# A change to a kernel

A Trainium2 kernel in raw Bass. Each change is traced through the code before it is run; then its result is given, and at the end why.

## The inputs

From the reference program:

~~~python
kernel_name = 'mk_audio_tower_d2_tok_audfeat1024_r4_413e8f'
~~~

The reference program's inputs, by name, type and shape:

~~~text
x: float32 [8, 128, 256]
L0_tok_W: float32 [256, 128]
L0_tok_b: float32 [256]
L0_attn_Wq: float32 [256, 256]
L0_attn_Wk: float32 [256, 256]
L0_attn_Wv: float32 [256, 256]
L0_attn_Wo: float32 [256, 256]
L0_attn_bo: float32 [256]
L0_ffn_gate_w: float32 [8, 256]
L0_ffn_gate_b: float32 [8]
L0_ffn_w1: float32 [8, 256, 1024]
L0_ffn_b1: float32 [8, 1024]
L0_ffn_w2: float32 [8, 1024, 256]
L0_ffn_b2: float32 [8, 256]
L1_attn_ln_gamma: float32 [256]
L1_attn_ln_beta: float32 [256]
L1_attn_Wq: float32 [256, 256]
L1_attn_bq: float32 [256]
L1_attn_Wk: float32 [256, 256]
L1_attn_bk: float32 [256]
L1_attn_Wv: float32 [256, 256]
L1_attn_bv: float32 [256]
L1_attn_Wo: float32 [256, 256]
L1_attn_bo: float32 [256]
L1_attn_mu: float32 [1, 1, 1, 1]
L1_ffn_weight: float32 [256, 256]
L1_ffn_bias: float32 [256]
~~~

## The kernel

This version passes the check below. Parts that the changes do not touch are left out, as marked.

~~~python
from contextlib import ExitStack
import concourse.bass as bass
from concourse import mybir
F32 = mybir.dt.float32
BF16 = mybir.dt.bfloat16
I32 = mybir.dt.int32
U32 = mybir.dt.uint32
U8 = mybir.dt.uint8
ALU = mybir.AluOpType
ACT = mybir.ActivationFunctionType
AX = mybir.AxisListType.X
P = 128
B, C_IN, T = 8, 128, 256
D, HEADS = 256, 16
DH = D // HEADS
QT = T // P
TILES = B * QT
TOKENS = TILES * P
DC = D // P
EXPERTS, HID = 8, 1024
HC = HID // P
TOPK = 2
PAIRS = HEADS // 2
MOE_TILES = (TOKENS * TOPK + EXPERTS * (P - 1)) // P
SLOTS = MOE_TILES * P
LN_EPS = 1e-5
# ... lines 27 to 37 left out
ROWS = SLOTS6 * DH
SHIFT_ROW = ROWS
Q_SLOTS = ((0, 1, 2), (3, 4), (5,))
K_SLOTS = ((0, 3, 5), (1, 4), (2,))
HALVES = HEADS // 2
def wait(eng, sem, count):
    if not (isinstance(count, int) and count <= 0):
        eng.wait_ge(sem, count)
def stages(batch, first, last):
    return not isinstance(batch, int) or first <= batch <= last
# ... lines 48 to 52 left out
def one(index):
    return bass.ds(index, 1)
def tower_kernel(nc, a, out):
    with ExitStack() as ctx:
# ... lines 57 to 67 left out
        w1T = sb("w1T", [P, 4, DC, D], F32)
# ... lines 69 to 72 left out
        bv1 = sb("bv1", [P, D], F32)
        bo1 = sb("bo1", [P, D], F32)
        ffn_b = sb("ffn_b", [P, D], F32)
        cols = sb("cols", [P, 4, DC], F32)
        neg_mu = sb("neg_mu", [P, 1], F32)
        ones_row = sb("ones_row", [1, P], F32)
        onesb = sb("onesb", [P, P], BF16)
        before = sb("before", [P, P], BF16)
# ... lines 81 to 86 left out
        gates = sb("gates", [P, TILES, TOPK], F32)
        pos = sb("pos", [P, TOPK, TILES], I32)
        ypos = sb("ypos", [P, TOPK, QT], I32)
# ... lines 90 to 140 left out
        wraw = carve([9, DC, D], F32, 4)
# ... lines 142 to 155 left out
        qkp = [carve([3, DC, T], BF16, 2) for _ in range(2)]
        qkr = [carve([DC, T], F32, 4) for _ in range(2)]
        stackq = carve([2, HEADS, T], BF16, 2)
        stackk = carve([2, HEADS, T], BF16, 2)
        vaug = carve([2, QT, HEADS, 32], F32, 4)
# ... lines 161 to 163 left out
        mT = carve([T], BF16, 2)
# ... lines 165 to 177 left out
        first = carve([2, PAIRS, 2, 512], F32, 4)
        second = carve([4, 2, 512], F32, 4)
        stackq1 = carve([2, HEADS, T], BF16, 2)
        stackk1 = carve([2, HEADS, T], BF16, 2)
        n_y = w0T[:, 0:TOPK]
# ... lines 183 to 186 left out
        n_xT = carve([DC, T], F32, 4)
        n_qkp = [carve([3, DC, T], BF16, 2) for _ in range(2)]
        n_qkr = [carve([DC, T], F32, 4) for _ in range(2)]
        n_vaug = carve([2, QT, HEADS, 32], F32, 4)
# ... lines 191 to 193 left out
        n_oT = carve([DC, T], F32, 4)
        n_gate = carve([QT, TOPK], F32, 4)
# ... lines 196 to 200 left out
        amax = carve([2, QT], F32, 4)
# ... lines 202 to 217 left out
        psum = ctx.enter_context(nc.psum_tensor("psum", [P, 8, 512], F32))
# ... lines 219 to 221 left out
        misc = [psum[:, 6, :], psum[:, 7, :]]
        turned = psum[:, 4:6, :]
        xg = nc.dram_tensor("xg", (EXPERTS * CAP, D), F32, kind="Internal").ap()
        yg = nc.dram_tensor("yg", (SLOTS, D), F32, kind="Internal").ap()
# ... lines 226 to 243 left out
        y_in = [sem(f"y_in{u}") for u in range(2)]
        S = {n: sem(n) for n in names}
        x_in = [sem(f"x_in{u}") for u in range(2)]
        LAST = B - 1
        def upto(eng, name, b, each=1):
            wait(eng, S[name], each * ((min(b, LAST) if isinstance(b, int) else b) + 1))
        def parity_count(k, u, d):
            return k + (u + d) // 2 + 1
# ... lines 252 to 256 left out
        def settled(eng):
            eng.sem_inc(S["settle"], 1)
        def batches(eng, iteration):
            for b in range(-2, 2):
                iteration(b, b % 2, b // 2)
            with eng.Fori(0, (B - 4) // 2) as it:
                for u in range(2):
                    iteration(it * 2 + (2 + u), u, it + 1)
            for b in range(B - 2, B + 2):
                iteration(b, b % 2, b // 2)
# ... lines 267 to 270 left out
        def load_tile(sp, i):
            r = sp.value_load(tile_row[0:1, i:i + 1], min_val=0, max_val=EXPERTS * CAP - P)
            sp.dma_start(xt_in[:, i % 2], xg[bass.ds(r, P), :]).then_inc(x_ld[i % 2], 16)
        def zero_tails(eng, experts):
            eng.wait_ge(S["set_done"], 1)
            eng.wait_ge(S["p_step"], 1)
            for e in experts:
                n = eng.value_load(cnt[0:1, e:e + 1], min_val=0, max_val=TOKENS)
                eng.dma_start(xg[bass.ds(n + e * CAP, P), :], zeros[:]).then_inc(S["zfill"], 16)
        TILE_E_STEP = 14
        LATE_LOADS = 16 * 16
        WT_STEPS = 10
        PLAN_STEPS = 19
        with nc.Block() as block:
            @block.sync
            def _(sp):
                def load_x(b, u, k):
                    wait(sp, S["scans_done"], 2 * (b - 1))
                    sp.dma_start(xin[:, u, :], a["x"][one(b), :, :].rearrange("o c t -> c (o t)")).then_inc(x_in[u], 16)
                def spread_row(dst, name, landed):
                    sp.dma_start(dst[:], row(a[name]).to_broadcast(list(dst.shape))).then_inc(landed, 16)
                load_x(0, 0, 0)
# ... lines 293 to 298 stand in the diff
                    sp.dma_start(wraw[:, 4 + i], a[name].rearrange("(j p) i -> p j i", p=P)).then_inc(S["w_in"], 16)
                sp.dma_start(graw[0:EXPERTS, :], a["L0_ffn_gate_w"]).then_inc(S["w_in"], 16)
                sp.dma_start(b1raw[0:EXPERTS, :], a["L0_ffn_b1"]).then_inc(S["w_in"], 16)
                for dst, name in ((bv1, "L1_attn_bv"), (bo1, "L1_attn_bo"), (ffn_b, "L1_ffn_bias")):
                    spread_row(dst, name, S["w_in"])
                with nc.allow_non_contiguous_dma(reason="256 scalars each, one per partition"):
                    for i, name in enumerate(["L1_attn_ln_gamma", "L1_attn_ln_beta", "L1_attn_bq", "L1_attn_bk"]):
                        if i < 2:
                            sp.dma_start(cols[:, i, :], a[name].rearrange("(j p) -> p j", p=P)).then_inc(S["w_in"], 16)
                            continue
                        for j in range(DC):
                            sp.dma_start(cols[:, i, j:j + 1], a[name][j * P:(j + 1) * P].rearrange("(h d o) -> d h o", h=HALVES, o=1)
                                         ).then_inc(S["w_in"], 16)
# ... lines 312 to 316 left out
                def spread(b, u, part, which, done, landed):
                    sp.wait_ge(done, b + 1)
                    if part == 0 and which == 0:
                        settled(sp)
                        wait(sp, S["st_mm"], PAIRS * (b - 1))
                    stack = (stackq, stackk)[which]
                    for slot in (Q_SLOTS, K_SLOTS)[which][part]:
                        sp.dma_start(stack[DH * slot:DH * (slot + 1), u].rearrange("d h t -> d (h t)"),
                                     qkp[which][:, part].rearrange("p j t -> p (j t)")).then_inc(landed, 16)
# ... lines 326 to 342 stand in the diff
                        load_w2(5)
                    if isinstance(b, int) and b == 1:
                        sp.wait_ge(S["wT_mm"], WT_STEPS)
# ... lines 346 to 351 stand in the diff
                zero_tails(sp, range(0, EXPERTS, 2))
                sp.wait_ge(S["p_step"], TILE_E_STEP)
# ... lines 354 to 360 left out
            def _(pool):
# ... lines 362 to 380 left out
                pool.affine_select(out=identb[:], in_=identb[:], compare_op=ALU.not_equal, fill=1.0, base=0,
                                   pattern=[[-1, P]], channel_multiplier=1).then_inc(S["consts"], 1)
                pool.affine_select(out=causal[:], in_=causal[:], compare_op=ALU.is_ge, fill=NEG, base=0,
                                   pattern=[[-1, P]], channel_multiplier=1).then_inc(S["consts"], 1)
                pool.memset(zeros[:], 0.0).then_inc(S["set_done"], 1)
# ... lines 386 to 391 stand in the diff
                    pool.tensor_scalar(veps[:, n, :], mv[:, n, :, 1], LN_EPS, None, ALU.add).then_inc(s_eps, 1)
                    pool.wait_ge(s_eps, b + 1)
                    pool.tensor_tensor(rstd[:, n, :], veps[:, n, :], half_exp[:], ALU.pow).then_inc(s_rstd, 1)
                def iteration(b, u, k):
# ... lines 396 to 406 left out
                    if stages(b - 2, 0, LAST):
                        pool.wait_ge(S["xslot_done"], b)
                        settled(pool)
                        for c in range(TOPK):
                            for q in range(QT):
                                pool.indirect_dma_start(
                                    out=xg, out_offset=bass.IndirectOffsetOnAxis(ap=xslot[:, c, q:q + 1], axis=0),
                                    in_=x2h[:, u, q, :], in_offset=None).then_inc(scat[u], 16)
                batches(pool, iteration)
                for u in range(2):
                    pool.wait_ge(scat[u], 16 + 16 * TOPK * QT * B // 2)
                pool.dma_start(w2s[:, EXPERTS - 1], a["L0_ffn_w2"][EXPERTS - 1].rearrange("(c p) n -> p c n", p=P)
# ... lines 419 to 426 stand in the diff
                    if n % 4 < 2:
                        src = src.rearrange("p k (h d) -> p k d h", h=HALVES)
                        w = w.rearrange("p k (d h) -> p k d h", h=HALVES)
                    act.wait_ge(S["wT_mm"], n + 2)
                    act.activation(w, src, ACT.Copy, scale=DH ** -0.5 if n % 4 == 0 else 1.0).then_inc(S["wT_done"], 1)
# ... lines 432 to 442 left out
                act.activation(tok_wT[:], misc[0][:, 0:D], ACT.Copy, scale=0.5).then_inc(S["wT_done"], 1)
                for n in range(4):
                    weight_copy(n)
# ... lines 446 to 451 stand in the diff
                        wait(act, S["v_mm"], b + 1)
                        act.copy(xT.rearrange("p c t -> p (c t)"), misc[1]).then_inc(S["xT_done"], 1)
                    if stages(b - 2, 0, LAST):
                        act.wait_ge(S["xt2_mm"], b - 1)
                        act.copy(x2T.rearrange("p c t -> p (c t)"), misc[0]).then_inc(S["xt2_done"], 1)
# ... lines 457 to 492 left out
                batches(act, iteration)
                zero_tails(act, range(1, EXPERTS, 2))
            @block.vector
# ... lines 496 to 502 stand in the diff
                                      ALU.subtract).then_inc(rest, 1)
                def split_last(b, which, second, last):
                    dve.wait_ge(second, b + 1)
                    dve.tensor_tensor(qkp[which][:, 2], qkr[which], qkp[which][:, 1], ALU.subtract).then_inc(last, 1)
                def statistics(b, n, s_stat, s_mv):
                    settled(dve)
                    for q in range(QT):
                        dve.bn_stats(bst[:, n, q, :], h[:, one(b * QT + q), :].rearrange("p o d -> p (o d)")).then_inc(s_stat, 1)
                    dve.wait_ge(s_stat, QT * (b + 1))
                    settled(dve)
                    for q in range(QT):
                        dve.bn_aggr(mv[:, n, q, :], bst[:, n, q, :]).then_inc(s_mv, 1)
# ... lines 515 to 525 left out
                def gate_logits(g):
# ... lines 527 to 531 left out
                    ins = dve.tensor_tensor(g_l[:], misc[1][:, 0:QT * EXPERTS].rearrange("p (q e) -> p q e", q=QT),
# ... lines 533 to 536 left out
                def choose_experts(g):
# ... lines 538 to 543 left out
                    for q in range(QT):
                        ins = dve.max(top[:, q, :], g_p[:, q, :])
                    link(g, ins)
                    settled(dve)
                    for q in range(QT):
                        ins = dve.max_index(topi[:, q, :], top[:, q, :], g_p[:, q, :])
# ... lines 550 to 556 left out
                def rank_tokens(g, u, before_it):
# ... lines 558 to 562 left out
                    for c in range(TOPK):
                        link(g, dve.tensor_tensor(sel[:, c], hot2[:, c], rk[:], ALU.mult))
                    link(g, dve.tensor_reduce(rk2[:], sel[:], AX, ALU.add))
                    dve.tensor_copy(rank[:, :, bass.ds(g * QT, QT)], rk2[:])
                    dve.wait_ge(scat[1 - u], before_it)
                    dve.scalar_tensor_tensor(out=xslot[:], in0=topf[:], scalar=float(CAP), in1=rk2[:], op0=ALU.mult,
# ... lines 569 to 577 stand in the diff
                            dve.wait_ge(S["sn_mm"], PAIRS * b + p + 1)
                            dve.tensor_reduce(mx[:, 2 * p:2 * p + 2, :],
                                              area3[p % 3][:, :, 0:3 * P].rearrange("p i (n k) -> p i n k", k=P),
                                              AX, ALU.max).then_inc(S["mx_done"], 1)
                        dve.wait_ge(S["mx_done"], PAIRS * (b + 1))
# ... lines 583 to 680 left out
            def _(pe):
# ... lines 682 to 709 left out
                def project_rows(bank, w, done):
                    for j in range(DC):
                        for c in range(DC):
                            mm = pe.matmul(bank[:, j * T:(j + 1) * T], w0T[:, w, c, j * P:(j + 1) * P], xT[:, c, :],
                                           start=(c == 0), stop=(c == DC - 1))
                    mm.then_inc(done, 1)
                def project_tokens(bank, x, w, done):
                    for q in range(QT):
                        for c in range(DC):
                            mm = pe.matmul(bank[:, q * D:(q + 1) * D], x[:, c, q * P:(q + 1) * P], w(c),
                                           start=(c == 0), stop=(c == DC - 1))
                    mm.then_inc(done, 1)
# ... lines 722 to 756 left out
                def weigh_values(b, u, g):
                    pe.wait_ge(S["exp_done"], PAIRS * b + 2 * g + 2)
                    if g == 0:
                        upto(pe, "v_done", b + 1)
                        wait(pe, S["on_done"], QT * b)
                    if g == 2:
                        wait(pe, S["oT_done"], b)
                    for kt in range(QT):
                        for i in range(4):
                            pr = probs[:, 2 * g + i // 2, i % 2]
                            dst = pv_out[32 * i:32 * i + 32, g]
                            mm = pe.matmul(dst if kt == 0 else dst[:, P:T], vaug[:, u, kt, head_of(4 * g + i), :],
                                           pr[:, 0:T] if kt == 0 else pr[:, T:T + P], start=(kt == 0), stop=(kt == 1))
                    mm.then_inc(S["pv_mm"], 1)
                def iteration(b, u, k):
# ... lines 772 to 777 left out
                    if stages(b + 1, 0, LAST):
                        pe.wait_ge(S["xh_done"], QT * (b + 2))
                        wait(pe, S["h1_done"], b - 1)
                        turn(misc[1], lambda q, c: xh[:, q, c * P:(c + 1) * P], S["xT_mm"])
                    if isinstance(b, int) and b == 0:
                        pe.wait_ge(S["wT_done"], WT_STEPS + 3)
                        pe.wait_ge(S["consts"], 15)
                        pe.wait_ge(S["ones_done"], 3)
                    if stages(b, 0, LAST):
                        scores_for_max(b, u)
                    if stages(b - 2, 0, LAST):
                        pe.wait_ge(S["xn_done"], QT * (b - 1))
                        wait(pe, S["xslot_done"], b - 1)
                        upto(pe, "h0_done", b + 1)
                        turn(misc[0], lambda q, c: x2h[:, u, q, c * P:(c + 1) * P], S["xt2_mm"])
# ... lines 793 to 879 left out
        with nc.Block() as block:
            @block.sync
            def _(sp):
                def iteration(i, u):
                    if i == 2:
                        sp.dma_start(w8, a["L1_ffn_weight"].rearrange("(j p) i -> p j i", p=P)).then_inc(S["w8_in"], 16)
                    v = 1 - u
                    if has(i + 3) and i + 3 >= 1:
                        wait(sp, S["tx_mm"], i + 2)
                        load_tile(sp, i + 3)
                        wait(sp, S["l1_hi"], i + 4 - W1_BUFS)
                        load_w1(sp, i + 3)
                    if has(i):
                        sp.wait_ge(S["y_ev"], i + 1)
                        sp.dma_start(yg[i * P:(i + 1) * P, :], yt[:, u]).then_inc(y_st[u], 16)
# ... lines 895 to 897 left out
            HALF = HC // 2
            @block.scalar
            def _(act):
                def iteration(i, u):
                    v = 1 - u
                    if has(i + 1):
# ... lines 904 to 906 left out
                        for c in range(HALF):
                            ins = act.activation(hidT[:, v, c, :], psum[:, 2 * v, c * P:(c + 1) * P], ACT.Relu,
                                                 bias=b1c[:, v, c:c + 1])
# ... lines 910 to 919 left out
            def _(dve):
# ... lines 921 to 950 left out
                def iteration(i, u):
                    v = 1 - u
                    if has(i + 1):
# ... lines 954 to 959 left out
                        for c in range(HALF, HC):
                            ins = dve.tensor_scalar(hidT[:, v, c, :], psum[:, 2 * v + 1, (c - HALF) * P:(c - HALF + 1) * P],
# ... lines 962 to 977 left out
            def _(pe):
# ... lines 979 to 991 left out
                def iteration(i, u):
# ... lines 993 to 1000 left out
                    if has(i):
# ... lines 1002 to 1024 left out
                        for c in range(HC):
                            mm = pe.matmul(psum[:, 4 + u, 0:D], hidT[:, u, c, :],
# ... lines 1027 to 1041 stand in the diff
                def spread(b, u, part, which, done, landed):
                    sp.wait_ge(done, b + 1)
                    if part == 0 and which == 0:
                        settled(sp)
                        wait(sp, S["s2_mm"], PAIRS * (b - 1))
                    stack = (stackq1, stackk1)[which]
                    for slot in (Q_SLOTS, K_SLOTS)[which][part]:
                        sp.dma_start(stack[DH * slot:DH * (slot + 1), u].rearrange("d h t -> d (h t)"),
                                     n_qkp[which][:, part].rearrange("p j t -> p (j t)")).then_inc(landed, 16)
                def iteration(b, u, k):
                    if stages(b + 1, 0, LAST):
                        spread(b + 1, 1 - u, 0, 0, S["n_qh"], S["n_stkq"])
                        spread(b + 1, 1 - u, 0, 1, S["n_kh"], S["n_stkk"])
                        spread(b + 1, 1 - u, 1, 0, S["n_qm"], S["n_stkq"])
# ... lines 1056 to 1062 stand in the diff
                    pool.wait_ge(got, QT * (b + 1))
                    settled(pool)
                    scale, shift = (1.0 + LN1_EPS, LN_EPS * LN1_EPS) if n == 0 else (1.0, LN_EPS)
# ... lines 1066 to 1097 stand in the diff
                def function(out, in_, f):
                    if f == ACT.Exp:
                        return act.activation(out, in_, ACT.Exp)
                    return act.activation(out, in_, ACT.Sigmoid, bias=neg_mu[:])
                def iteration(b, u, k):
                    v = 1 - u
                    def pass1(p):
                        if stages(b, 0, LAST):
                            act.wait_ge(S["s1_mm"], PAIRS * b + p + 1)
                            function(first[:, u, p], area[p % 2], FIRST[u]).then_inc(S["f1_done"], 1)
                    def high(which, got, landed, done):
                        act.wait_ge(got, b + 2)
                        wait(act, landed, 16 * SLOTS6 * (b + 1))
                        for j in range(DC):
                            ins = act.activation(n_qkp[which][:, 0, j], misc[which][:, j * T:(j + 1) * T], ACT.Identity,
                                                 bias=cols[:, 2 + which, j:j + 1])
                        ins.then_inc(done, 1)
# ... lines 1115 to 1146 stand in the diff
                    pass1(7)
                    if stages(b, 0, LAST):
                        for p in range(PAIRS):
# ... lines 1150 to 1160 stand in the diff
                        dve.bn_stats(n_bst[:, n, q, :], h[:, one(b * QT + q), :].rearrange("p o d -> p (o d)")).then_inc(s_stat, 1)
                    dve.wait_ge(s_stat, QT * (b + 1))
                    settled(dve)
                    for q in range(QT):
                        dve.bn_aggr(n_mom[:, n, q, :], n_bst[:, n, q, :]).then_inc(s_mv, 1)
                def split_rest(b, which, got, rest):
                    dve.wait_ge(got, b + 1)
                    for j in range(DC):
                        ins = dve.scalar_tensor_tensor(out=n_qkr[which][:, j], in0=misc[which][:, j * T:(j + 1) * T],
                                                       scalar=cols[:, 2 + which, j:j + 1], in1=n_qkp[which][:, 0, j],
                                                       op0=ALU.add, op1=ALU.subtract)
                    ins.then_inc(rest, 1)
                def split_last(b, which, second_part, last):
                    dve.wait_ge(second_part, b + 1)
                    dve.tensor_tensor(n_qkp[which][:, 2], n_qkr[which], n_qkp[which][:, 1], ALU.subtract).then_inc(last, 1)
# ... lines 1176 to 1188 stand in the diff
                        o1 = turned.rearrange("p q (h c) -> p q h c", c=32)
                        for q in range(QT):
                            dve.reciprocal(n_rr[:, q, :], o1[:, q, :, DH]).then_inc(S["n_rr"], 1)
                        for q in range(QT):
                            dve.wait_ge(S["n_rr"], QT * (b - 1) + q + 1)
                            wait(dve, S["n_ot2"], b - 1)
                            dve.tensor_tensor(n_onat[:, q].rearrange("p (j h d) -> p h j d", j=DC, d=DH),
                                              o1[:, q, :, 0:DH].rearrange("p (h j) d -> p h j d", j=DC),
                                              n_rr[:, q, :].rearrange("p (h j o) -> p h j o", j=DC, o=1).to_broadcast([P, HALVES, DC, DH]),
                                              ALU.mult).then_inc(S["n_on"], 1)
                    if stages(b + 1, 0, LAST):
                        wait(dve, S["n_qm"], b + 1)
# ... lines 1201 to 1241 stand in the diff
                        for q in range(QT):
                            dve.tensor_scalar(x3[:, one((b - 1) * QT + q), :], h[:, one((b - 1) * QT + q), :],
                                              n_mom[:, 1, q, 0:1], n_rs[:, 1, q:q + 1], ALU.subtract,
                                              ALU.mult).then_inc(S["x3_done"], 1)
                        dve.wait_ge(S["x3_done"], QT * b)
                        wait(dve, S["am_done"], 2 * (b - 1))
                        settled(dve)
                        dve.tensor_reduce(amax[:, 0], x3[:, bass.ds((b - 1) * QT, QT), :], AX, ALU.max,
# ... lines 1250 to 1256 stand in the diff
                def turn(bank, src, done):
                    for c in range(DC):
                        for q in range(QT):
                            mm = pe.transpose(bank[:, c * T + q * P:c * T + (q + 1) * P], src(q, c), ident[:])
                    mm.then_inc(done, 1)
                def project_rows(bank, w, done):
                    for j in range(DC):
                        for c in range(DC):
# ... lines 1265 to 1276 stand in the diff
                        for kt in range(QT):
                            mm = pe.matmul(area[p % 2][:, i, kt * T:(kt + 1) * T],
# ... lines 1279 to 1281 left out
                def weigh_values(b, u, g):
                    products_made(pe, b, 2 * g)
                    products_made(pe, b, 2 * g + 1)
                    if g == 0:
                        pe.wait_ge(S["n_v_done"], b + 1)
                        wait(pe, S["n_on"], QT * b)
                    for kt in range(QT):
                        for i in range(4):
                            mm = pe.matmul(pv_out[32 * i:32 * i + 32, g], n_vaug[:, u, kt, head_of(4 * g + i), :],
                                           first[:, u, 2 * g + i // 2, i % 2, kt * T:(kt + 1) * T],
                                           start=(kt == 0), stop=(kt == QT - 1))
                    mm.then_inc(S["n_pv"], 1)
                def iteration(b, u, k):
                    v = 1 - u
                    def pass1(p):
                        if stages(b, 0, LAST):
                            if p == 0:
                                pe.wait_ge(S["n_stkq"], 16 * SLOTS6 * (b + 1))
                                pe.wait_ge(S["n_stkk"], 16 * SLOTS6 * (b + 1))
                            if p < 2:
                                wait(pe, S["f2_done"], PAIRS * b - 1 + p)
# ... lines 1303 to 1346 stand in the diff
                                pe.wait_ge(S["f1_done"], PAIRS * b + 7 + p)
# ... lines 1348 to 1356 stand in the diff
                for b in range(B):
                    sp.wait_ge(S["f_out"], b + 1)
# ... lines 1359 to 1362 left out
            def _(act):
# ... lines 1364 to 1369 left out
                def rounded(b):
# ... lines 1371 to 1373 left out
                    act.activation(f_o[:, b % 2].rearrange("p q d -> p (q d)"), psum[:, 4 + b % 2, :], ACT.Copy,
                                   scale=scale_o).then_inc(S["f_o"], 1)
# ... lines 1376 to 1481 left out
~~~

## The check

Each version is built for the chip and then run in the instruction-level simulator with its race detector on. The run must end, and the outputs must be finite and agree with the reference within bounds. A version can fail by a data race, a semaphore race, a deadlock, NaN or inf, wrong values, a read of memory that it has not written, or a refusal by the build. The simulator fills memory that was never written with NaN and refuses most reads of bytes that still belong to an earlier tile.

## Change 1, to the kernel above

~~~diff
--- before.py
+++ after.py
@@ -293,6 +293,8 @@
                 sp.dma_start(wraw[:, 8, :, 0:C_IN],
                              a["L0_tok_W"].rearrange("(j p) i -> p j i", p=P)).then_inc(S["w_tok"], 16)
                 spread_row(tok_b, "L0_tok_b", S["w_tok"])
+                for i, name in enumerate(["L0_attn_Wq", "L0_attn_Wk", "L0_attn_Wv", "L0_attn_Wo"]):
+                    sp.dma_start(wraw[:, i], a[name].rearrange("(j p) i -> p j i", p=P)).then_inc(S["w_heads"], 16)
                 load_x(1, 1, 0)
                 spread_row(bo0, "L0_attn_bo", S["w_in"])
                 for i, name in enumerate(["L1_attn_Wq", "L1_attn_Wk", "L1_attn_Wv", "L1_attn_Wo"]):
@@ -326,17 +328,6 @@
                 def iteration(b, u, k):
                     if stages(b + 2, 2, LAST):
                         load_x(b + 2, u, k + 1)
-                    if stages(b, 0, LAST):
-                        sp.wait_ge(S["mT_done"], b + 1)
-                        sp.dma_start(stackq[SHIFT_ROW:SHIFT_ROW + 1, u], mT[0:HEADS, :]).then_inc(S["mrow"], 16)
-                    if stages(b + 1, 0, LAST):
-                        v = 1 - u
-                        spread(b + 1, v, 0, 0, S["qh_done"], S["stk_q"])
-                        spread(b + 1, v, 0, 1, S["kh_done"], S["stk_k"])
-                        spread(b + 1, v, 1, 0, S["qm_done"], S["stk_q"])
-                        spread(b + 1, v, 1, 1, S["km_done"], S["stk_k"])
-                        spread(b + 1, v, 2, 0, S["ql_done"], S["stk_q"])
-                        spread(b + 1, v, 2, 1, S["kl_done"], S["stk_k"])
                     if isinstance(b, int) and b == 0:
                         load_w2(0)
                         load_w2(4)
@@ -346,6 +337,21 @@
                         for e in range(1, 4):
                             load_w2(e)
                         load_b2()
+                    if stages(b, 0, LAST):
+                        sp.wait_ge(S["mT_done"], b + 1)
+                        sp.dma_start(stackq[SHIFT_ROW:SHIFT_ROW + 1, u], mT[0:HEADS, :]).then_inc(S["mrow"], 16)
+                    if stages(b + 1, 0, LAST):
+                        v = 1 - u
+                        both = not isinstance(b, int) or b >= 0
+                        spread(b + 1, v, 0, 0, S["qh_done"], S["stk_q"])
+                        if both:
+                            spread(b + 1, v, 0, 1, S["kh_done"], S["stk_k"])
+                        spread(b + 1, v, 1, 0, S["qm_done"], S["stk_q"])
+                        if both:
+                            spread(b + 1, v, 1, 1, S["km_done"], S["stk_k"])
+                        spread(b + 1, v, 2, 0, S["ql_done"], S["stk_q"])
+                        if both:
+                            spread(b + 1, v, 2, 1, S["kl_done"], S["stk_k"])
                 batches(sp, iteration)
                 sp.wait_ge(S["xT_mm"], B)
                 load_w2(6)
@@ -386,6 +392,9 @@
                 pool.dma_start(gate_b[:], row(a["L0_ffn_gate_b"]).to_broadcast([P, EXPERTS])).then_inc(scat[0], 16)
                 pool.dma_start(neg_mu[:], a["L1_attn_mu"].rearrange("a b c d -> (a b) (c d)").to_broadcast([P, 1])
                                ).then_inc(scat[1], 16)
+                pool.wait_ge(S["consts"], 15)
+                pool.wait_ge(S["set_done"], 1)
+                pool.memset(stackk[SHIFT_ROW:SHIFT_ROW + 1], 1.0).then_inc(S["ones_done"], 1)
                 def norm_scale(b, n, got, s_eps, s_rstd):
                     pool.wait_ge(got, QT * (b + 1))
                     settled(pool)
@@ -419,8 +428,6 @@
                                ).then_inc(S["w_late"], 16)
             @block.scalar
             def _(act):
-                for i, name in enumerate(["L0_attn_Wq", "L0_attn_Wk", "L0_attn_Wv", "L0_attn_Wo"]):
-                    act.dma_start(wraw[:, i], a[name].rearrange("(j p) i -> p j i", p=P)).then_inc(S["w_heads"], 16)
                 def weight_copy(n):
                     src = psum[:, n % 4, :].rearrange("p (k o) -> p k o", o=P)
                     w = (w0T, w1T)[n // 4][:, n % 4].rearrange("p c (j o) -> p (c j) o", o=P)
@@ -446,6 +453,11 @@
                 def iteration(b, u, k):
                     v = 1 - u
                     if isinstance(b, int) and b == 0:
+                        for part, done in enumerate((S["kh_done"], S["km_done"], S["kl_done"])):
+                            act.wait_ge(done, 1)
+                            for slot in K_SLOTS[part]:
+                                act.dma_start(stackk[DH * slot:DH * (slot + 1), 0].rearrange("d h t -> d (h t)"),
+                                              qkp[1][:, part].rearrange("p j t -> p (j t)")).then_inc(S["stk_k"], 16)
                         late_copies()
                     if stages(b + 1, 0, LAST):
                         act.wait_ge(S["xT_mm"], b + 2)
@@ -496,7 +508,8 @@
             def _(dve):
                 dve.memset(decay, 1.0 - ALPHA).then_inc(S["ones_done"], 1)
                 dve.memset(xslot[:], 0).then_inc(S["xslot_done"], 1)
-                dve.wait_ge(S["ones_done"], 1)
+                dve.memset(vaug[:, :, :, :, DH:32], 1.0).then_inc(S["ones_done"], 1)
+                dve.wait_ge(S["ones_done"], 2)
                 def split_rest(b, which, first, rest):
                     dve.wait_ge(first, b + 1)
                     dve.tensor_tensor(qkr[which], misc[which].rearrange("p (c t) -> p c t", c=DC), qkp[which][:, 0],
@@ -569,9 +582,6 @@
                                              op1=ALU.add).then_inc(S["xslot_done"], 1)
                     assert step[0] == GATE_STEPS, step[0]
                 def iteration(b, u, k):
-                    if isinstance(b, int) and b == 0:
-                        dve.memset(vaug[:, :, :, :, DH:32], 1.0).then_inc(S["ones_done"], 1)
-                        dve.memset(stackk[SHIFT_ROW:SHIFT_ROW + 1], 1.0).then_inc(S["ones_done"], 1)
                     if stages(b, 0, LAST):
                         wait(dve, S["mneg_done"], 2 * b)
                         for p in range(PAIRS):
@@ -1027,15 +1037,13 @@
                                            w2s[:, one(e), c, :].rearrange("p o n -> p (o n)"), start=(c == 0), stop=(c == HC - 1))
                         mm.then_inc(S["l2_mm"], 1)
                 moe_tiles(iteration)
-        POOL_PAIRS = (2, 5)
+        def all_batches(iteration):
+            for b in range(-2, B + 2):
+                iteration(b, b % 2, b // 2)
         def products_made(eng, b, p):
             if p < 0:
                 b, p = b - 1, p + PAIRS
-            if p in POOL_PAIRS:
-                wait(eng, S["prodP"], len(POOL_PAIRS) * b + POOL_PAIRS.index(p) + 1)
-            else:
-                mine = [x for x in range(PAIRS) if x not in POOL_PAIRS]
-                wait(eng, S["prodD"], len(mine) * b + mine.index(p) + 1)
+            wait(eng, S["prodD"], PAIRS * b + p + 1)
         with nc.Block() as block:
             @block.sync
             def _(sp):
@@ -1056,7 +1064,7 @@
                         spread(b + 1, 1 - u, 1, 1, S["n_km"], S["n_stkk"])
                         spread(b + 1, 1 - u, 2, 0, S["n_ql"], S["n_stkq"])
                         spread(b + 1, 1 - u, 2, 1, S["n_kl"], S["n_stkk"])
-                batches(sp, iteration)
+                all_batches(iteration)
             @block.gpsimd
             def _(pool):
                 def norm_scale(b, n, got, s_eps, s_rstd):
@@ -1066,32 +1074,29 @@
                     pool.tensor_scalar(n_veps[:, n, :], n_mom[:, n, :, 1], scale, shift, ALU.mult, ALU.add).then_inc(s_eps, 1)
                     pool.wait_ge(s_eps, b + 1)
                     pool.tensor_tensor(n_rs[:, n, :], n_veps[:, n, :], half_exp[:], ALU.pow).then_inc(s_rstd, 1)
-                def multiply(b, u, p):
-                    pool.wait_ge(S["f2_done"], PAIRS * b + p + 1)
-                    pool.tensor_tensor(first[:, u, p], first[:, u, p], second[:, p % 4], ALU.mult).then_inc(S["prodP"], 1)
+                def gather(b, u):
+                    pool.wait_ge(S["ypos_done"], 2 * (b + 1))
+                    wait(pool, S["comb_done"], 4 * b)
+                    settled(pool)
+                    for c in range(TOPK):
+                        for q in range(QT):
+                            pool.indirect_dma_start(
+                                out=n_y[:, c, q, :], out_offset=None, in_=yg,
+                                in_offset=bass.IndirectOffsetOnAxis(ap=ypos[:, c, q:q + 1], axis=0)).then_inc(y_in[u], 16)
                 def iteration(b, u, k):
-                    if stages(b + 2, 0, LAST):
-                        pool.wait_ge(S["ypos_done"], 2 * (b + 3))
-                        wait(pool, S["comb_done"], 4 * (b + 2))
-                        settled(pool)
-                        for c in range(TOPK):
-                            for q in range(QT):
-                                pool.indirect_dma_start(
-                                    out=n_y[:, c, q, :], out_offset=None, in_=yg,
-                                    in_offset=bass.IndirectOffsetOnAxis(ap=ypos[:, c, q:q + 1], axis=0)).then_inc(y_in[u], 16)
                     if stages(b - 1, 0, LAST):
                         pool.wait_ge(S["n_xh"], QT * b)
                         v = h[:, bass.ds((b - 1) * QT, QT), :]
                         pool.tensor_tensor(v, v, bo1[:].rearrange("p (o d) -> p o d", o=1).to_broadcast([P, QT, D]),
                                            ALU.add).then_inc(S["n_hbo"], 1)
+                    if stages(b + 3, 1, LAST):
+                        gather(b + 3, 1 - u)
                     if stages(b + 2, 0, LAST):
                         norm_scale(b + 2, 0, S["n_mv"], S["n_eps"], S["n_rstd"])
                     if stages(b - 1, 0, LAST):
                         norm_scale(b - 1, 1, S["m_mv"], S["m_eps"], S["m_rstd"])
-                    if stages(b, 0, LAST):
-                        for p in POOL_PAIRS:
-                            multiply(b, u, p)
-                batches(pool, iteration)
+                gather(0, 0)
+                all_batches(iteration)
             @block.scalar
             def _(act):
                 FIRST = (ACT.Exp, ACT.Sigmoid)
@@ -1115,32 +1120,34 @@
                     def second_part(which, got, done):
                         act.wait_ge(got, b + 2)
                         act.copy(n_qkp[which][:, 1], n_qkr[which]).then_inc(done, 1)
+                    def turned_x(c):
+                        if stages(b + 1, 0, LAST):
+                            act.wait_ge(S["n_xT_mm"], b + 2)
+                            wait(act, S["n_v_mm"], b + 1)
+                            act.activation(n_xT[:, c], misc[1][:, c * T:(c + 1) * T], ACT.Identity,
+                                           scale=cols[:, 0, c:c + 1], bias=cols[:, 1, c:c + 1]).then_inc(S["n_xT_done"], 1)
+                    turned_x(0)
                     pass1(0)
+                    turned_x(1)
                     pass1(1)
-                    pass1(2)
                     if stages(b - 1, 0, LAST):
                         act.wait_ge(S["n_pv"], 4 * b)
                         wait(act, S["n_ot1"], b - 1)
                         act.copy(n_oa, pv_out).then_inc(S["n_oa"], 1)
-                    if stages(b + 1, 0, LAST):
-                        act.wait_ge(S["n_xT_mm"], b + 2)
-                        wait(act, S["n_v_mm"], b + 1)
-                        for c in range(DC):
-                            ins = act.activation(n_xT[:, c], misc[1][:, c * T:(c + 1) * T], ACT.Identity,
-                                                 scale=cols[:, 0, c:c + 1], bias=cols[:, 1, c:c + 1])
-                        ins.then_inc(S["n_xT_done"], 1)
+                    pass1(2)
                     pass1(3)
                     if stages(b + 1, 0, LAST):
                         high(0, S["n_q_mm"], S["n_stkq"], S["n_qh"])
                     pass1(4)
                     if stages(b + 1, 0, LAST):
                         high(1, S["n_k_mm"], S["n_stkk"], S["n_kh"])
-                        second_part(0, S["n_qr"], S["n_qm"])
-                    pass1(5)
                     if stages(b - 1, 0, LAST):
                         act.wait_ge(S["n_ot2"], b)
                         wait(act, S["n_wo"], b - 1)
                         act.copy(n_oT.rearrange("p c t -> p (c t)"), misc[0]).then_inc(S["n_oT"], 1)
+                    if stages(b + 1, 0, LAST):
+                        second_part(0, S["n_qr"], S["n_qm"])
+                    pass1(5)
                     if stages(b + 1, 0, LAST):
                         second_part(1, S["n_kr"], S["n_km"])
                     pass1(6)
@@ -1150,11 +1157,9 @@
                             act.wait_ge(S["s2_mm"], PAIRS * b + p + 1)
                             products_made(act, b, p - 4)
                             function(second[:, p % 4], area[p % 2], FIRST[v]).then_inc(S["f2_done"], 1)
-                batches(act, iteration)
+                all_batches(iteration)
             @block.vector
             def _(dve):
-                dve.memset(n_vaug[:, :, :, :, DH:32], 1.0).then_inc(S["set_done"], 1)
-                dve.memset(amax[:, 1], 0.0).then_inc(S["set_done"], 1)
                 def statistics(b, n, s_stat, s_mv):
                     settled(dve)
                     for q in range(QT):
@@ -1176,13 +1181,24 @@
                 def multiply(b, u, p):
                     dve.wait_ge(S["f2_done"], PAIRS * b + p + 1)
                     dve.tensor_tensor(first[:, u, p], first[:, u, p], second[:, p % 4], ALU.mult).then_inc(S["prodD"], 1)
+                def places(b):
+                    dve.tensor_copy(ypos[:], pos[:, :, bass.ds(b * QT, QT)]).then_inc(S["ypos_done"], 1)
+                    dve.tensor_copy(n_gate, gates[:, bass.ds(b * QT, QT), :]).then_inc(S["ypos_done"], 1)
                 def iteration(b, u, k):
                     v = 1 - u
                     if stages(b + 2, 0, LAST):
-                        wait(dve, y_in[v], 64 * (parity_count(k, u, 1)))
-                        dve.tensor_copy(ypos[:], pos[:, :, bass.ds((b + 2) * QT, QT)]).then_inc(S["ypos_done"], 1)
-                        wait(dve, S["comb_done"], 4 * (b + 2))
-                        dve.tensor_copy(n_gate, gates[:, bass.ds((b + 2) * QT, QT), :]).then_inc(S["ypos_done"], 1)
+                        dve.wait_ge(y_in[u], 64 * (parity_count(k, u, 2)))
+                        dve.wait_ge(S["ypos_done"], 2 * (b + 3))
+                        for c in range(TOPK):
+                            for q in range(QT):
+                                hv = h[:, one((b + 2) * QT + q), :].rearrange("p o d -> p (o d)")
+                                if c == 1:
+                                    dve.wait_ge(S["comb_done"], 4 * (b + 2) + q + 1)
+                                dve.scalar_tensor_tensor(out=hv, in0=n_y[:, c, q, :], scalar=n_gate[:, q, c:c + 1], in1=hv,
+                                                         op0=ALU.mult, op1=ALU.add).then_inc(S["comb_done"], 1)
+                        dve.wait_ge(S["comb_done"], 4 * (b + 3))
+                    if stages(b + 3, 1, LAST):
+                        places(b + 3)
                     if stages(b - 1, 0, LAST):
                         dve.wait_ge(S["n_ot1"], b)
                         wait(dve, S["n_on"], QT * (b - 1))
@@ -1201,41 +1217,34 @@
                         split_rest(b + 1, 0, S["n_qh"], S["n_qr"])
                         split_rest(b + 1, 1, S["n_kh"], S["n_kr"])
                     if stages(b + 2, 0, LAST):
-                        dve.wait_ge(y_in[u], 64 * (parity_count(k, u, 2)))
-                        dve.wait_ge(S["ypos_done"], 2 * (b + 3))
-                        for c in range(TOPK):
-                            for q in range(QT):
-                                hv = h[:, one((b + 2) * QT + q), :].rearrange("p o d -> p (o d)")
-                                if c == 1:
-                                    dve.wait_ge(S["comb_done"], 4 * (b + 2) + q + 1)
-                                dve.scalar_tensor_tensor(out=hv, in0=n_y[:, c, q, :], scalar=n_gate[:, q, c:c + 1], in1=hv,
-                                                         op0=ALU.mult, op1=ALU.add).then_inc(S["comb_done"], 1)
-                        dve.wait_ge(S["comb_done"], 4 * (b + 3))
                         wait(dve, S["n_xh"], QT * (b + 2))
                         statistics(b + 2, 0, S["n_stat"], S["n_mv"])
                     if stages(b + 1, 0, LAST):
                         split_last(b + 1, 0, S["n_qm"], S["n_ql"])
-                        dve.wait_ge(S["n_v_mm"], b + 2)
-                        dve.tensor_tensor(n_vaug[:, v, :, :, 0:DH], misc[1].rearrange("p (q h d) -> p q h d", q=QT, h=HEADS),
-                                          bv1[:].rearrange("p (o h d) -> p o h d", o=1, h=HEADS).to_broadcast([P, QT, HEADS, DH]),
-                                          ALU.add).then_inc(S["n_v_done"], 1)
-                        split_last(b + 1, 1, S["n_km"], S["n_kl"])
                     if stages(b - 1, 0, LAST):
                         dve.wait_ge(S["n_wo"], b)
                         dve.wait_ge(S["n_hbo"], b)
                         hv = h[:, bass.ds((b - 1) * QT, QT), :]
                         dve.tensor_tensor(hv, misc[0].rearrange("p (q d) -> p q d", q=QT), hv, ALU.add).then_inc(S["n_h3"], 1)
-                        dve.wait_ge(S["n_h3"], b)
-                        wait(dve, S["x3_done"], QT * (b - 1))
-                        statistics(b - 1, 1, S["m_stat"], S["m_mv"])
                     if stages(b + 2, 0, LAST):
                         wait(dve, S["n_xT_mm"], b + 2)
                         dve.wait_ge(S["n_rstd"], b + 3)
                         for q in range(QT):
                             dve.tensor_scalar(n_xh[:, q:q + 1, :], h[:, one((b + 2) * QT + q), :], n_mom[:, 0, q, 0:1],
                                               n_rs[:, 0, q:q + 1], ALU.subtract, ALU.mult).then_inc(S["n_xh"], 1)
+                    if stages(b + 1, 0, LAST):
+                        split_last(b + 1, 1, S["n_km"], S["n_kl"])
+                    if stages(b - 1, 0, LAST):
+                        dve.wait_ge(S["n_h3"], b)
+                        wait(dve, S["x3_done"], QT * (b - 1))
+                        statistics(b - 1, 1, S["m_stat"], S["m_mv"])
+                    if stages(b + 1, 0, LAST):
+                        dve.wait_ge(S["n_v_mm"], b + 2)
+                        dve.tensor_tensor(n_vaug[:, v, :, :, 0:DH], misc[1].rearrange("p (q h d) -> p q h d", q=QT, h=HEADS),
+                                          bv1[:].rearrange("p (o h d) -> p o h d", o=1, h=HEADS).to_broadcast([P, QT, HEADS, DH]),
+                                          ALU.add).then_inc(S["n_v_done"], 1)
                     for p in range(PAIRS):
-                        if p not in POOL_PAIRS and stages(b, 0, LAST):
+                        if stages(b, 0, LAST):
                             multiply(b, u, p)
                     if stages(b - 1, 0, LAST):
                         dve.wait_ge(S["m_rstd"], b)
@@ -1250,7 +1259,10 @@
                                           apply_absolute_value=True).then_inc(S["am_done"], 1)
                         dve.wait_ge(S["am_done"], 2 * b - 1)
                         dve.tensor_tensor(amax[:, 1], amax[:, 1], amax[:, 0], ALU.max).then_inc(S["am_done"], 1)
-                batches(dve, iteration)
+                places(0)
+                dve.memset(n_vaug[:, :, :, :, DH:32], 1.0).then_inc(S["set_done"], 1)
+                dve.memset(amax[:, 1], 0.0).then_inc(S["set_done"], 1)
+                all_batches(iteration)
             @block.tensor
             def _(pe):
                 pe.wait_ge(S["set_done"], 3)
@@ -1265,12 +1277,11 @@
                             mm = pe.matmul(bank[:, j * T:(j + 1) * T], w1T[:, w, c, j * P:(j + 1) * P], n_xT[:, c, :],
                                            start=(c == 0), stop=(c == DC - 1))
                     mm.then_inc(done, 1)
-                def project_tokens(bank, x, w, done):
-                    for q in range(QT):
-                        for c in range(DC):
-                            mm = pe.matmul(bank[:, q * D:(q + 1) * D], x[:, c, q * P:(q + 1) * P], w1T[:, w, c, :],
-                                           start=(c == 0), stop=(c == DC - 1))
-                    mm.then_inc(done, 1)
+                def project_token_tile(bank, x, w, q):
+                    for c in range(DC):
+                        mm = pe.matmul(bank[:, q * D:(q + 1) * D], x[:, c, q * P:(q + 1) * P], w1T[:, w, c, :],
+                                       start=(c == 0), stop=(c == DC - 1))
+                    return mm
                 def scores(b, u, p, done):
                     for i in range(2):
                         hd = 2 * p + i
@@ -1303,44 +1314,47 @@
                             else:
                                 pe.wait_ge(S["f1_done"], PAIRS * b + p - 1)
                             scores(b, u, p, S["s1_mm"])
-                    pass1(0)
-                    pass1(1)
-                    if stages(b - 1, 0, LAST):
-                        weigh_values(b - 1, v, 2)
-                    pass1(2)
-                    if stages(b - 1, 0, LAST):
-                        weigh_values(b - 1, v, 3)
                     if stages(b + 1, 0, LAST):
                         pe.wait_ge(S["n_xh"], QT * (b + 2))
                         wait(pe, S["n_v_done"], b + 1)
                         turn(misc[1], lambda q, c: n_xh[:, q, c * P:(c + 1) * P], S["n_xT_mm"])
+                    pass1(0)
+                    if stages(b - 1, 0, LAST):
+                        weigh_values(b - 1, v, 2)
+                    pass1(1)
+                    pass1(2)
+                    if stages(b - 1, 0, LAST):
+                        weigh_values(b - 1, v, 3)
                     pass1(3)
+                    if stages(b + 1, 0, LAST):
+                        pe.wait_ge(S["n_xT_done"], DC * (b + 2))
+                        wait(pe, S["n_h3"], b - 1)
+                        project_rows(misc[0], 0, S["n_q_mm"])
                     if stages(b - 1, 0, LAST):
                         pe.wait_ge(S["n_oa"], b)
                         for q in range(QT):
                             for g in range(4):
                                 mm = pe.transpose(turned[:, q, g * P:(g + 1) * P], n_oa[:, g, q * P:(q + 1) * P], ident[:])
                         mm.then_inc(S["n_ot1"], 1)
-                    if stages(b + 1, 0, LAST):
-                        pe.wait_ge(S["n_xT_done"], b + 2)
-                        wait(pe, S["n_h3"], b - 1)
-                        project_rows(misc[0], 0, S["n_q_mm"])
                     pass1(4)
                     if stages(b + 1, 0, LAST):
                         project_rows(misc[1], 1, S["n_k_mm"])
-                    pass1(5)
                     if stages(b - 1, 0, LAST):
                         pe.wait_ge(S["n_on"], QT * b)
                         upto(pe, "n_qr", b + 1)
                         turn(misc[0], lambda q, c: n_onat[:, q, c * P:(c + 1) * P], S["n_ot2"])
+                    pass1(5)
+                    if stages(b - 1, 0, LAST):
+                        pe.wait_ge(S["n_oT"], b)
+                        project_token_tile(misc[0], n_oT, 3, 0)
                     pass1(6)
+                    if stages(b - 1, 0, LAST):
+                        project_token_tile(misc[0], n_oT, 3, 1).then_inc(S["n_wo"], 1)
+                    pass1(7)
                     if stages(b + 1, 0, LAST):
                         pe.wait_ge(S["n_kr"], b + 2)
-                        project_tokens(misc[1], n_xT, 2, S["n_v_mm"])
-                    pass1(7)
-                    if stages(b - 1, 0, LAST):
-                        pe.wait_ge(S["n_oT"], b)
-                        project_tokens(misc[0], n_oT, 3, S["n_wo"])
+                        project_token_tile(misc[1], n_xT, 2, 0)
+                        project_token_tile(misc[1], n_xT, 2, 1).then_inc(S["n_v_mm"], 1)
                     if stages(b, 0, LAST):
                         for p in range(PAIRS):
                             if p < 2:
@@ -1348,9 +1362,10 @@
                             else:
                                 pe.wait_ge(S["f2_done"], PAIRS * b + p - 1)
                             scores(b, u, p, S["s2_mm"])
-                            if p in (5, 7):
-                                weigh_values(b, u, (p - 5) // 2)
-                batches(pe, iteration)
+                            if p == 6:
+                                weigh_values(b, u, 0)
+                        weigh_values(b, u, 1)
+                all_batches(iteration)
         with nc.Block() as block:
             @block.sync
             def _(sp):
~~~

### Trace

1. The hunks in order.
 - sync setup: the four L0 head-weight loads (`wraw[:, 0..3]`, `w_heads`) come from the scalar queue.
 - sync iteration: weight loads go first. The three K spreads of batch 0 are skipped.
 - gpsimd: waits `consts` 15 and `set_done` 1, then memsets `stackk[SHIFT_ROW]`, raising `ones_done`.
 - scalar: loads leave. At b=0 it issues the K spreads of batch 0 on `stk_k`.
 - vector: the `vaug` memset moves up front, and the wait becomes `ones_done` 2. Both memsets at b=0 go.
 - Attention block 2: loops become a Python range. Products all go to vector (`prodD`, 8 per batch), and gathers run one batch ahead (`ypos`, `n_gate`, `n_y`, `y_in`).
 - `n_xT_done` counts DC per batch, and misc[0]/misc[1] work is reordered on scalar, vector and tensor.

2. Head loads. Are the bytes and the count the same? Four DMAs into `wraw[:, 0..3]`, each 16 on `w_heads`, total 64 as before. All still come from one queue, and nothing printed in front of them on sync waits except `load_x(0,0,0)`, whose count -2 is skipped. The consumer waits stand in left-out lines, and the total is unchanged.

3. K spreads of batch 0. `K_SLOTS` has 3+2+1=6 slots, so scalar adds 96 to `stk_k`. It waits `kh_done`, `km_done`, `kl_done` at 1, whose producers belong to iteration -1. Could sync's increments for batch 1 mix with these 96? Sync waits `kh_done` 2 first. The scalar queue issues the six DMAs at the top of b=0, before the batch-1 K work. Whether the L0 high-part copy waits `stk_k` 96 before it overwrites `qkp[1]` is in left-out lines 457-492; the block-2 analogue prints `wait(act, landed, 16 * SLOTS6 * (b + 1))`. Nothing printed shows a fault.

4. Sync order at b=-1 and b=0. At b=-1, `both` is False, so only Q parts go, on `qh_done`, `qm_done`, `ql_done` 1. At b=0, `load_w2(0)` and `load_w2(4)` precede the `mT_done` 1 wait. At b=1 sync waits `wT_mm` 10 before batch 1's mT row. The wT matmuls come from tensor and need scalar copies. Tensor at b=0 itself waits `wT_done` 13, which `late_copies` at scalar b=0 supplies, apparently after the new DMAs. Those DMAs wait `kl_done` 1, a vector result of iteration -1, so no cycle appears.

5. `ones_done`. Vector now runs:
`dve.memset(decay, 1.0 - ALPHA).then_inc(S["ones_done"], 1)`
`dve.memset(vaug[:, :, :, :, DH:32], 1.0).then_inc(S["ones_done"], 1)`
`dve.wait_ge(S["ones_done"], 2)`
Gpsimd runs `pool.memset(stackk[SHIFT_ROW:SHIFT_ROW + 1], 1.0).then_inc(S["ones_done"], 1)`.
Which increments can bring the value to 2? Decay and vaug, or decay and the gpsimd memset. Is the gpsimd increment ordered after vector's wait? Its gates are `consts` 15 and `set_done` 1. The latter is gpsimd's own `zeros` memset. The printed `consts` increments are gpsimd's own, the rest in lines 362-380 of that engine's section. The three vector instructions before the wait raise `ones_done` and `xslot_done`, never `consts`, and no printed line makes gpsimd wait for vector. The engines are independent instruction streams in the Trainium skill's architecture page, so the order is open.

6. Does that matter for the check? If gpsimd is quick, the wait of 2 passes with decay and stackk done while vaug is in flight. A typical schedule may reach 2 by vector alone, because gpsimd has its constants first. The count is still ambiguous: on the printed lines gpsimd's increment is unordered with vector's intermediate wait. In the earlier code all three increments were vector's, and the wait of 1 had only decay ahead of it. Tensor's wait of 3 is the full total and stays sound. This is a wait that different increments can meet.

7. Is the `stackk` row legal? ROWS = 6*16 = 96, a quadrant start, an SBUF memset on gpsimd. The spreads write partitions 0-95, so they are disjoint. Tensor reads after `ones_done` 3.

8. Gather pipeline. `gather(0,0)` waits `ypos_done` 2, which `places(0)` gives. At b=-2 (u=0,k=-1) vector waits `y_in[0]` 64*(-1+1+1)=64. It combines to `comb_done` 4, then `places(1)` raises `ypos_done` to 4. Gpsimd's `gather(1, 1)` waits 4 and `comb_done` 4. At b=-1 vector waits `y_in[1]` 64 and `ypos_done` 4. Middle b=2: u=0,k=1, `y_in[0]` 192, the third even gather, batch 4. Last b=5: batch 7, u=1,k=2, 256, and no further places. `ypos` is rewritten only after its gather landed, `n_y` only after the combine.

9. misc[1] and `n_xT`. Tensor at b waits `n_xh` 2(b+2) and `n_v_done` b+1, and transposes. Scalar's `turned_x(0)` and `turned_x(1)` wait `n_xT_mm` b+2 and `n_v_mm` b+1, and tensor waits `n_xT_done` 2(b+2). At b=-1 that is 2, and at b=6 it is 16, matching. K overwrites bank 7 after both reads, V after `n_kr`.

10. misc[0]. Q follows `n_h3` b-1, the onat turn follows `n_qr`, and token tile 0 follows `n_oT` b. Tile 1 raises `n_wo` after in-order matmuls, and vector reads on `n_wo`. Scalar's `n_oT` copy needs `n_ot2`, which needs vector's `n_on`, which needs `n_ot1`. `n_ot1` follows `n_oa`, copied after pass1(1). The last `n_pv` of b-1 comes after tensor's pass1(2), which needs `f1_done` 8b+1 only. No cycle.

11. Products and tail. `products_made` waits 8b+p+1 on vector's in-order multiplies. `weigh_values(b,u,0)` after p=6 needs products 0 and 1, and group 1 needs 2 and 3. Scalar's p=4 needs product 0, which vector reaches after `n_v_mm`, issued before pass 2. Groups 2 and 3 run next iteration before scalar's `n_pv` 4b. The moved `n_vaug` memset covers columns DH:32 only, and tensor waits `set_done` 3. Closed by counts.

12. Weighing. Block 2 counts and bank order hold on the printed lines. The fault met first is at setup: vector's wait for `ones_done` 2, which gpsimd's unordered increment can help satisfy. The forecast is a semaphore race report; the remaining doubt is whether hidden `consts` increments order gpsimd after that wait.

Verdict before the run: it fails with a semaphore race (chance of passing: 24 in 100).

### Result

The version failed with a semaphore race.

~~~text
SemaphoreRace: Pool (I-377) increments semaphore 118:ones_done from 2 to 3 and is not ordered after DVE (I-1076)'s wait for it >= 2, which can be met by DVE (I-1072) (incremented it to 1), DVE (I-1074) (incremented it to 2) and also by DVE (I-1072) (incremented it to 1) and this update: on hardware the wait may pass after either.
~~~

## Trying a fix

Steps 5 and 6 found this fault. DVE (I-1072) and (I-1074) are the decay and `vaug` memsets; Pool (I-377) is the `stackk` memset. Its increment of 118:ones_done must follow both of DVE's, so a wait for 2 on gpsimd before that memset suffices.

~~~diff
--- before.py
+++ after.py
@@ -395,4 +395,5 @@
                 pool.wait_ge(S["consts"], 15)
                 pool.wait_ge(S["set_done"], 1)
+                pool.wait_ge(S["ones_done"], 2)
                 pool.memset(stackk[SHIFT_ROW:SHIFT_ROW + 1], 1.0).then_inc(S["ones_done"], 1)
                 def norm_scale(b, n, got, s_eps, s_rstd):
~~~

Gpsimd's increment now follows both increments that vector's wait for 2 counts, so it cannot stand in for `vaug`. The total stays 3 for tensor. Vector's two memsets come before its first wait, so the new wait closes no cycle. The remaining risk is a second fault that this one hid: the split `stk_k` increments, whose order likely rests on a left-out wait, or the reordered attention block. Chance of passing: 82 in 100.

The patched version failed with a data race.

~~~text
RaceCondition: Serialization hazard (Pool instruction with Q7 core 0 writing SBUF partitions 96-111 then Pool instruction with Q7 core 6 writing SBUF partitions 96-111): the earlier instruction is Pool instruction #24 and engine Pool is only synchronized with Pool instructions through #21 when the current instruction issues; two Q7 cores both reading, or both writing, the same 16 SBUF partitions at the same time can corrupt data and hang the Pool engine (seen on trn2 hardware). Make the Pool engine wait for the earlier instruction's completion before it issues the current one.
Earlier instruction:
I-378 :  PL Memset wait:S[ones_done]>=2 out=[dt.bfloat16@arena_set+7865856:[[81408, 1], [1, 8192]]] mode=Const constant=16256  update:S[ones_done]++1
Current instruction:
[cut]
~~~

### A second try, on top of the first

The first fault is gone: I-378 carries the wait for `ones_done` 2, and no semaphore race is reported. Another fault that it hid now shows. The `stackk` memset starts at partition 96, and a Pool compute instruction counts its Q7 cores from its start partition, so core 0 writes partitions 96-111. A later Pool instruction starting at partition 0 writes them with core 6; its text is cut, and it is likely the first `norm_scale` operation. Pool is synchronized only through its #21, while the memset is #24, because nothing on gpsimd waits for the memset's own increment. Change 1 set this off by moving the memset from vector to gpsimd. The repair supplies Pool's wait for `ones_done` 3 directly behind the memset, which covers every later Pool instruction. The waits in front already cover the constants.

~~~diff
--- before.py
+++ after.py
@@ -397,4 +397,5 @@
                 pool.wait_ge(S["ones_done"], 2)
                 pool.memset(stackk[SHIFT_ROW:SHIFT_ROW + 1], 1.0).then_inc(S["ones_done"], 1)
+                pool.wait_ge(S["ones_done"], 3)
                 def norm_scale(b, n, got, s_eps, s_rstd):
                     pool.wait_ge(got, QT * (b + 1))
~~~

The count 3 is reached only by vector's two increments and this memset, so the wait shows the memset complete before Pool issues anything further. It depends on nothing later and cannot deadlock. The other printed Pool compute operations in both attention blocks cover all 128 partitions and agree on the cores. What remains is a hidden fault in later code: the batch 0 K spreads or the reordered second block. Chance of passing: 82 in 100.

The patched version passed the check.

The run confirms both waits in the simulator: the second orders the `stackk` memset before later Pool work. It was not run on a chip. The patch cures both faults and keeps the memset on gpsimd, but gives up its overlap with vector's `vaug` memset and with the Pool instructions behind it. For the first fault, vector could wait for 3 instead. Naming `norm_scale` rested on cut text and left-out lines; moved spreads were not tested alone.

## Why change 1 failed

The rule for the first fault: an increment that a wait for at least a count did not count is safe when it is ordered after the wait, or after the increments that the wait counted. Before the change, all three increments were vector's in program order, and the early wait for 1 preceded the other two.

The rule for the second: Q7 cores are counted from the operand's start partition, so two Pool compute instructions with different start partitions can put two cores on the same 16 partitions. The Trainium skill's GPSIMD page says that consecutive Pool instructions are no barrier between cores; here both instructions write the same 16 partitions, so the later one needs a wait or an explicit drain behind the earlier one. Vector wrote the row before, so these cores never met there.

On a chip vector's wait could have passed early, with decay still finished. Harm from that is not visible in the printed lines. The second hazard is real on trn2.

The trace in hindsight. Step 5 decided the first fault: it listed the two ways to reach 2 and found no printed order between gpsimd's increment and vector's wait. Step 6 expected vector alone to reach 2 in a typical schedule, and the message's "from 2 to 3" agrees.

Step 12 left open whether hidden `consts` increments order gpsimd after the wait; the message settles that they do not. Step 7 checked the start partition, the memory and the disjoint rows, but did not ask which Q7 core writes partition 96, so the second fault went unseen. Step 3 rested on left-out lines 457-492 and step 4 on the unseen body of `late_copies`. The patched version keeps the moved K spreads and the block-2 reordering, so its pass supports steps 3, 4 and 8 to 11 in the simulator.

To carry over. When an instruction that increments a shared semaphore moves to another engine, list for every wait below the total which increments can make up its count, and require every increment that the wait does not count to be ordered after that wait or after the increments it counts.
